# A change to a kernel

A Trainium2 kernel in raw Bass. Each change is traced through the code before it is run; then its result is given, and at the end why.

## The inputs

From the reference program:

~~~python
kernel_name = 'mk_adaln_ffn_d1_seqx_r4_560e10'
~~~

The reference program's inputs, by name, type and shape:

~~~text
x: float32 [16, 256, 256]
condB_zX: float32 [16]
condB_zY: float32 [16]
condB_zR: float32 [16]
L0_ffn_ln1_w: float32 [256]
L0_ffn_ln1_b: float32 [256]
L0_ffn_in_proj_w: float32 [768, 256]
L0_ffn_in_proj_b: float32 [768]
L0_ffn_out_proj_w: float32 [256, 256]
L0_ffn_out_proj_b: float32 [256]
L0_ffn_ln2_w: float32 [256]
L0_ffn_ln2_b: float32 [256]
L0_ffn_router_w: float32 [8, 256]
L0_ffn_w1: float32 [8, 256, 512]
L0_ffn_w2: float32 [8, 512, 256]
~~~

## The kernel

This version passes the check below. Parts that the changes do not touch are left out, as marked.

~~~python
from contextlib import ExitStack
import concourse.bass as bass
from concourse import mybir
P = 128
F32 = mybir.dt.float32
F32R = mybir.dt.float32r
BF16 = mybir.dt.bfloat16
I32 = mybir.dt.int32
U32 = mybir.dt.uint32
ALU = mybir.AluOpType
ACT = mybir.ActivationFunctionType
AX = mybir.AxisListType.X
EPS = 1e-5
def adaln_moe_block(nc, x, zX, zY, zR, ln1_w, ln1_b, in_w, in_b, out_w, out_b, ln2_w, ln2_b,
                    router_w, w1, w2, out):
    S, B, H = x.shape
    NH, D = 16, H // 16
# ... lines 18 to 24 stand in the diff
    NPV = 3
    ctx = ExitStack()
    with ctx:
        def sb(name, shape, dt=F32):
            return ctx.enter_context(nc.sbuf_tensor(name, shape, dt))
        def psum(name):
            return ctx.enter_context(nc.psum_tensor(name, [P, 512], F32))
        def sem(name):
            return ctx.enter_context(nc.semaphore(name))
        def pair(name):
# ... lines 35 to 48 stand in the diff
        wqkv = sb("wqkv", [P, HC, 3 * H])
# ... lines 50 to 64 left out
        qk_prod = sb("qk_prod", [P, 2, TP * H])
# ... lines 66 to 68 left out
        x1 = sb("x1", [P, 2, H])
# ... lines 70 to 83 stand in the diff
        xT_hi = sb("xT_hi", [P, HC, P], F32R)
# ... lines 85 to 87 left out
        y = sb("y", [P, 2, H])
# ... lines 89 to 103 stand in the diff
        w1raw = kv[:, 8:16, :]
# ... lines 105 to 107 left out
        gbuf = kv[:, 0:2 * NC, :].rearrange("p (i k) h -> p i k h", k=2)
# ... lines 109 to 135 stand in the diff
        @block.sync
        def _(sp):
            def col(a):
# ... lines 139 to 165 left out
            def stage_w1(e):
                if e >= 2:
                    sp.wait_ge(s["w1_lo_ready"], e - 1)
                sp.dma_start(w1raw[:, 4 * (e % 2):4 * (e % 2) + 4, :].rearrange("p (k u) h -> p k (u h)", k=HC),
                             w1[e].rearrange("(k p) f -> p k f", p=P)).then_inc(w1_staged[e % 2], 16)
            stage_w1(0)
# ... lines 172 to 195 stand in the diff
                if 2 <= g + 3 < E:
                    stage_w1(g + 3)
# ... lines 198 to 206 stand in the diff
                                 w2[e].rearrange("(k p) h -> p k h", p=P)).then_inc(s["w2_in"], 16)
# ... lines 208 to 243 stand in the diff
                if g >= NC:
                    sp.wait_ge(s["out_ready"], g - NC + 1)
                sp.dma_start(x1buf[:, i, :], x1_d[:, g, :]).then_inc(base_in[i], 16)
                sp.dma_start(xbuf[:, i, :], x[p, c * P:(c + 1) * P, :]).then_inc(base_in[i], 16)
            def combine_out(g):
                c, p = half_of(g)
# ... lines 250 to 269 stand in the diff
            for i in range(NC):
# ... lines 271 to 281 stand in the diff
                               pattern=[[-1, P]], channel_multiplier=1).then_inc(s["const_ready"], 1)
            pool.wait_ge(s["z_in"], 16 * 3)
            link(pool.tensor_tensor(alpha[:, 0, :], z[:, 0, :], z[:, 1, :], ALU.add))
            link(pool.tensor_scalar(alpha[:, 0, :], alpha[:, 0, :], -2.0, None, ALU.mult))
            link(pool.tensor_tensor(alpha[:, 0, :], alpha[:, 0, :], z[:, 2, :], ALU.add))
            pool.tensor_scalar(alpha[:, 1, :], z[:, 2, :], -1.0, None, ALU.mult).then_inc(s["alpha_ready"], 1)
            def later_constants():
                link(pool.memset(ones_b[:, :], 1.0))
# ... lines 290 to 297 stand in the diff
                    pool.wait_ge(s["bias_lo_in"], 16)
                pool.wait_ge(s["w1_hi_ready"], e + 1)
                part = slice(e * HC * F, (e + 1) * HC * F)
                pool.tensor_tensor(w1_lo[:, part], w1raw[:, 4 * (e % 2):4 * (e % 2) + 4, :].rearrange("p a h -> p (a h)"),
                                   w1_hi[:, part].bitcast(F32), ALU.subtract).then_inc(s["w1_lo_ready"], 1)
# ... lines 303 to 308 left out
            def diffuse(g):
# ... lines 310 to 314 left out
                pool.tensor_tensor(d, d, xud[:, i, 1, :], ALU.add).then_inc(s["du_ready"], 1)
            def deviation(g, k):
                pool.wait_ge(s[("stats1", "stats2")[k]], g + 1)
# ... lines 318 to 385 stand in the diff
            def flat(t):
# ... lines 387 to 421 left out
            def turned_in(j):
                act.wait_ge(s["x_tr"], j + 1)
                affine(xT, b_x, 1).then_inc(s["xT_sb"], 1)
                act.wait_ge(s["xT_sb"], j + 1)
                act.activation(flat(xT_hi), xT[:, :], ACT.Copy).then_inc(s["xT_hi_sb"], 1)
# ... lines 427 to 432 left out
            def store(j, i):
                act.wait_ge(s["y_sb"], j + 1)
                act.dma_start(ys_d[bass.ds(j * P, P), :], y[:, i, :]).then_inc(y_out[i], 16)
            def result(j):
                act.wait_ge(s["y_ready"], j + 1)
# ... lines 438 to 464 stand in the diff
                act.activation(q[:, g % 2, :], b_qk[:, 0:H], ACT.Copy).then_inc(s["qkv_sb"], 1)
                if p == 8:
                    act.wait_ge(s["w1_lo_ready"], E)
                if p == 0 and g > 0:
                    act.wait_ge(s["sc_ready"], g)
                act.activation(kv[:, p, :], b_qk[:, H:2 * H], ACT.Copy).then_inc(s["qkv_sb"], 1)
# ... lines 471 to 476 stand in the diff
                    if g - 1 >= 1:
                        act.wait_ge(s["o_ready"], g - 1)
                    act.activation(flat(aT), b_at[:, 0:H], ACT.Copy).then_inc(s["aT_sb"], 1)
                if g - 2 >= 0:
# ... lines 481 to 483 left out
                    affine(flat(h2T), b_tr, 1).then_inc(s["h2T_sb"], 1)
                if g == -3:
                    scale(0)
                    setup()
# ... lines 488 to 494 stand in the diff
                    act.activation(pr[:, 0:n], sc[:, 0:n], ACT.Exp, scale=SCALE).then_inc(s["exp_ready"], 1)
                if 0 < g + 3 < G:
                    scale(g + 3)
                if 0 <= g + 1 < G and not early:
# ... lines 499 to 505 stand in the diff
                        act.wait_ge(s["params_in"], 16 * 4)
                    if g + 2 >= 1:
                        act.wait_ge(s["qkv_ready"], g + 2)
# ... lines 509 to 538 stand in the diff
            def tick(ins):
                count[0] += 1
                ins.then_inc(s["dve_chain"], 1)
                return count[0]
            def need(n):
                dve.wait_ge(s["dve_chain"], n)
            def link(ins):
                need(tick(ins))
            def spread(col, n, m):
                return col.rearrange("p (n o) -> p n o", o=1).to_broadcast([P, n, m])
# ... lines 549 to 559 left out
            def low(j):
                dve.wait_ge(s["xT_hi_sb"], j + 1)
                dve.tensor_tensor(xT_lo[:, :, :].rearrange("p k b -> p (k b)"), xT[:, :],
                                  xT_hi[:, :, :].rearrange("p k b -> p (k b)").bitcast(F32), ALU.subtract).then_inc(s["xT_lo_sb"], 1)
            def result(j):
# ... lines 565 to 631 stand in the diff
                    d = du[:, (g + 2) % DU, :]
                    dve.wait_ge(s["du_ready"], g + 3)
                    st = tick(dve.bn_stats(small[:, 48:54], d))
# ... lines 635 to 640 left out
                if 0 <= g < G:
# ... lines 642 to 645 left out
                    made, summed = [], []
# ... lines 647 to 670 left out
                if 0 <= g < G:
                    need(summed[-1])
                    most = tick(dve.tensor_reduce(small[:, 0:NH], scv, AX, ALU.max))
# ... lines 674 to 689 left out
                if 0 <= g < G:
# ... lines 691 to 695 left out
                    def value_products(m):
                        t0, t1 = m * TP, min(T, m * TP + TP)
                        at = PIECES[g] + m
                        if at >= NPV:
                            dve.wait_ge(s["pv_used"], at - NPV + 1)
                        ins = dve.tensor_tensor(pv_prod[:, at % NPV, 0:(t1 - t0) * H].rearrange("p (t n d) -> p t n d", n=NH, d=D),
# ... lines 702 to 715 left out
                    last = value_products(0)
                    for m in range(1, NPIECE[g]):
                        if T - m * TP == 1 and last is not None:
                            add_pairs(m - 1, last)
                            last = None
                        this = value_products(m)
                        if last is not None:
                            add_pairs(m - 1, last)
                        last = this
                    if last is not None:
# ... lines 726 to 757 stand in the diff
            pe.wait_ge(s["const_ready"], 1)
            pe.wait_ge(s["win_in"], 16 * 3)
            for k in range(HC):
                for bank, t0 in (((b_x, b_h), (b_t, b_y))[k][0], 0), (((b_x, b_h), (b_t, b_y))[k][1], 4):
                    for t in range(4):
                        mm = pe.transpose(bank[:, t * P:(t + 1) * P], wraw[:, t0 + t, k * P:(k + 1) * P], ident[:, :])
                    mm.then_inc(s["wT_ready"], 1)
            for k in range(HC):
# ... lines 766 to 772 stand in the diff
                    mm = pe.transpose(b_x[:, k * P:(k + 1) * P], xin[:, i, k * P:(k + 1) * P], ident[:, :])
                mm.then_inc(s["x_tr"], 1)
            def expert(j):
                return pe.value_load(tab[0:1, bass.ds(j, 1)], min_val=0, max_val=E - 1)
# ... lines 777 to 789 left out
            def down(j, e):
# ... lines 791 to 793 left out
                for k in range(FC):
# ... lines 795 to 819 stand in the diff
                if g + 4 < G:
                    pe.wait_ge(s["hT_sb"], g + 5)
# ... lines 822 to 830 stand in the diff
                    if g - 2 >= 1:
                        pe.wait_ge(s["lg_sb"], g - 2)
# ... lines 833 to 843 left out
                if 0 <= g + 1 < G:
# ... lines 845 to 852 left out
                    for bank, a, b in ((b_qk, 0, 2 * H), (b_v, 2 * H, 3 * H)):
                        pe.matmul(bank[:, 0:b - a], ones_r[:, :], bias[:, a:b], start=True, stop=False)
# ... lines 855 to 862 stand in the diff
# ... lines 863 to 868 left out
                if 0 <= g < G:
# ... lines 870 to 872 left out
                    for m in range(NPIECE[g]):
                        at = PIECES[g] + m
                        n = rows_left(g, min(TP, T - m * TP))
                        pe.wait_ge(s["pv_piece"], at + 1)
                        for t in range(n):
                            for k in range(HC):
                                lo = t * H + k * P
                                mm = pe.matmul(b_at[:, k * P:(k + 1) * P], pv_prod[:, at % NPV, lo:lo + P], ident[:, :],
                                               start=(m == 0 and t == 0 and k == 0), stop=(m == NPIECE[g] - 1 and t == n - 1),
                                               skip_group_check=True)
# ... lines 883 to 916 stand in the diff
# ... lines 917 to 930 left out
~~~

## The check

Each version is built for the chip and then run in the instruction-level simulator with its race detector on. The run must end, and the outputs must be finite and agree with the reference within bounds. A version can fail by a data race, a semaphore race, a deadlock, NaN or inf, wrong values, a read of memory that it has not written, or a refusal by the build. The simulator fills memory that was never written with NaN and refuses most reads of bytes that still belong to an earlier tile.

## Change 1, to the kernel above

~~~diff
--- before.py
+++ after.py
@@ -18,7 +18,13 @@
     E, _, F = w1.shape
     HC, FC = H // P, F // P
     G = B // P * S
-    TILES = 2 * S + E - 1
+    ENDS = (12, 24, G)
+    GROUPS = [range(a, b) for a, b in zip((0,) + ENDS, ENDS)]
+    NG = len(GROUPS)
+    GMAX = max(len(r) for r in GROUPS)
+    NTILES = [2 * len(r) + E - 1 for r in GROUPS]
+    FIRST = [sum(NTILES[:r]) for r in range(NG + 1)]
+    ALL = FIRST[NG]
     SCALE = float(D) ** -0.5
     DU = 5
     TP = 4
@@ -35,14 +41,14 @@
             return [sem(f"{name}{i}") for i in range(2)]
         hn2_d = nc.dram_tensor("hn2_d", [P, G, H], F32).ap()
         x1_d = nc.dram_tensor("x1_d", [P, G, H], F32).ap()
-        xs_d = nc.dram_tensor("xs_d", [2 * TILES * P, H], F32).ap()
-        ys_d = nc.dram_tensor("ys_d", [2 * TILES * P, H], F32).ap()
+        xs_d = nc.dram_tensor("xs_d", [ALL * P, H], F32).ap()
+        ys_d = nc.dram_tensor("ys_d", [ALL * P, H], F32).ap()
         ident = sb("ident", [P, P])
         ones_r = sb("ones_r", [2, P], F32R)
         lower = sb("lower", [P, P], BF16)
         ones_b = sb("ones_b", [P, P], BF16)
-        iota_i = sb("iota_i", [P, TILES], I32)
-        iota_t = sb("iota_t", [P, TILES])
+        iota_i = sb("iota_i", [P, max(NTILES)], I32)
+        iota_t = sb("iota_t", [P, max(NTILES)])
         ln = sb("ln", [P, 4, HC])
         z = sb("z", [P, 3, S])
         alpha = sb("alpha", [P, 2, S])
@@ -70,14 +76,16 @@
         small = sb("small", [P, 64])
         mv = sb("mv", [P, 2, 2])
         rstd = sb("rstd", [P, 3])
-        logits = sb("logits", [P, S, E])
+        logits = sb("logits", [P, G, E])
+        gates = sb("gates", [P, G, 2])
         top8 = sb("top8", [P, G, 8])
-        idx8 = sb("idx8", [P, S, 8], U32)
-        idxf = sb("idxf", [P, S, 2])
+        idx8 = sb("idx8", [P, G, 8], U32)
+        idxf = sb("idxf", [P, 2, GMAX])
         smalli = sb("smalli", [P, 8], I32)
-        chosen = sb("chosen", [P, S * E], BF16)
-        slot = sb("slot", [P, 2, G], U32)
-        tab = sb("tab", [P, 2 * TILES], I32)
+        chosen = sb("chosen", [P, GMAX * E], BF16)
+        slot_row = sb("slot_row", [P, 2, G], U32)
+        tab = sb("tab", [P, ALL], I32)
+        zeros = sb("zeros", [P, H])
         rows = sb("rows", [P, 2, H])
         xin = sb("xin", [P, 2, H])
         xT = sb("xT", [P, HC * P])
@@ -89,15 +97,16 @@
         b_tr, b_qk, b_v, b_at, b_x, b_h, b_t, b_y = [psum(n) for n in
             ("b_tr", "b_qk", "b_v", "b_at", "b_x", "b_h", "b_t", "b_y")]
         names = """const_ready params_in z_in win_in bias_in wT_ready wT_sb wr_sb bias_split bias_lo_in alpha_ready
-            w1_hi_ready w1_lo_ready w2_in zero_ready zero_done
+            w1_hi_ready w1_lo_ready w2_in zero_ready
             sums_ready scaled du_ready stats1 stats2 rstd1 rstd2 xhat1 xhat2 hT_ready hT_sb h2T_ready h2T_sb
             qkv_ready qkv_sb sc_ready exp_ready pv_piece pv_used aT_sb o_ready x1_ready lg_ready lg_sb
-            rt_sub rt_exp rt_m rt_cum slots_ready
+            rt_sub rt_exp rt_m rt_cum rt_cum_sb slots_ready
             x_tr xT_sb xT_hi_sb xT_lo_sb h_ready gelu_done hT2_ready hmT_sb y_ready y_sb
             out_ready dve_chain pool_chain""".split()
         s = {n: sem(n) for n in names}
         w1_staged, x_in, x1_stored, hn2_stored, rows_in, scattered, xin_in, y_out = [pair(n) for n in
             ("w1_staged", "x_in", "x1_stored", "hn2_stored", "rows_in", "scattered", "xin_in", "y_out")]
+        zero_done = [sem(f"zero_done{i}") for i in range(NG)]
         NC = 4
         gathered, base_in, stored = [[sem(f"{n}{i}") for i in range(NC)] for n in ("gathered", "base_in", "stored")]
         wraw = kv[:, 0:8, :]
@@ -109,27 +118,37 @@
         x1buf = kv[:, 8:8 + NC, :]
         xbuf = kv[:, 12:12 + NC, :]
         obuf = kv[:, 16:16 + NC, :]
-        rt = qk_prod[:, 0, 0:4 * S * E].rearrange("p (a n) -> p a n", a=4)
         NPIECE = [(g % S) // TP + 1 for g in range(G)]
         PIECES = [sum(NPIECE[:g]) for g in range(G + 1)]
-        ROUTE0 = S + 1
-        SCATTER = {ROUTE0 + 1: range(0, 6), ROUTE0 + 2: range(6, 12), ROUTE0 + 3: range(12, S)}
-        PLACES = {2: (0, 2), 3: (0, 1, 3)}
+        NPLACES = 2 + S // TP
+        ROUTE = {GROUPS[r][-1] + 2: r for r in range(NG - 1)}
+        SCATTER = {}
+        for g, r in ROUTE.items():
+            for i, step in enumerate(GROUPS[r]):
+                SCATTER[g + 1 + i // NPLACES, i % NPLACES] = step
+        PLACES = {0: (), 1: (0,), 2: (0, 2), 3: (0, 1, 3), 4: (0, 1, 3, 4)}
+        COUNTS = dict(zip(range(S, G + 2), [2, 2, 2, 2, 2, 2, 3, 3, 3, 3, 3, 2, 4, 4, 4, 4, 1, 1]))
         SLOTS = {}
         at = -1
-        for g, k in zip(range(ROUTE0 + 4, G), [2, 2, 2, 3, 3, 3, 3, 3, 3, 3]):
+        for g, k in COUNTS.items():
             for place in PLACES[k]:
                 SLOTS[g, place] = at
                 at += 1
-        LEFT = range(at, TILES)
-        NPLACES = 2 + S // TP
+        LEFT = range(at, ALL)
+        TAIL = LEFT[2]
+        COMBINE = FIRST[NG - 1] + 2
+        def group_of(j):
+            return [r for r in range(NG) if j >= FIRST[r]][-1]
         QKV_EARLY = 6
-        ZT = 6
-        ZEROS = [(t, min(ZT, 2 * TILES - t)) for t in range(0, 2 * TILES, ZT)]
+        ZT = 5
+        ZEROS = [(t, min(ZT, FIRST[r + 1] - t), r) for r in range(NG) for t in range(FIRST[r], FIRST[r + 1], ZT)]
         ZERO_FROM = 2
-        W2_FROM = 8
+        W2_FROM = 6
         def rows_left(g, n):
             return n - n // 2 if g >= S else n
+        LOOPS = (ALL - 2 - (TAIL + 2)) // 2
+        def rt(i, n, k=1):
+            return qk_prod[:, 0, i * GMAX * E:(i * GMAX + k * n) * E]
         def half_of(g):
             return g // S, g % S
         block = ctx.enter_context(nc.Block())
@@ -172,24 +191,34 @@
             stage_w1(1)
             sp.wait_ge(s["bias_split"], 2)
             sp.dma_start(bias[1:2, :].bitcast(F32), blo.bitcast(F32)).then_inc(s["bias_lo_in"], 16)
-            def tile_in(j, i, waits=True):
-                if waits:
+            def tile_in(j):
+                if j in FIRST:
+                    for i in range(2):
+                        sp.wait_ge(scattered[i], 32 * len([g for g in range(ENDS[group_of(j)]) if g % 2 == i]))
+                if j >= 2:
                     sp.wait_ge(s["x_tr"], j - 1)
-                sp.dma_start(xin[:, i, :], xs_d[bass.ds(j * P, P), :]).then_inc(xin_in[i], 16)
+                sp.dma_start(xin[:, j % 2, :], xs_d[j * P:(j + 1) * P, :]).then_inc(xin_in[j % 2], 16)
             def rows_back(g):
                 i = g % 2
+                sp.wait_ge(hn2_stored[i], 16 * (g // 2 + 1))
                 if g >= 2:
                     sp.wait_ge(scattered[i], 32 * (g // 2))
                 sp.dma_start(rows[:, i, :], hn2_d[:, g, :]).then_inc(rows_in[i], 16)
-            def slot_at(g, place):
-                t = SLOTS.get((g, place))
-                if t == -1:
-                    for i in range(2):
-                        sp.wait_ge(scattered[i], 16 * S)
-                    tile_in(0, 0, False)
-                    tile_in(1, 1, False)
-                if t is not None and t + 3 < TILES:
-                    tile_in(t + 3, (t + 3) % 2)
+            def slot(j):
+                if j == -1:
+                    tile_in(0)
+                    tile_in(1)
+                if j + 3 < ALL:
+                    tile_in(j + 3)
+            def place(g, n):
+                if (g, n) in SLOTS:
+                    slot(SLOTS[g, n])
+                if (g, n) in SCATTER:
+                    step = SCATTER[g, n]
+                    if step == 0:
+                        rows_back(0)
+                        rows_back(1)
+                    rows_back(step + 2)
             for g in range(-3, G + 2):
                 if 2 <= g + 4 < G:
                     load(g + 4)
@@ -198,9 +227,9 @@
                 if 0 <= g - ZERO_FROM < len(ZEROS):
                     if g == ZERO_FROM:
                         sp.wait_ge(s["zero_ready"], 1)
-                    t, n = ZEROS[g - ZERO_FROM]
+                    t, n, r = ZEROS[g - ZERO_FROM]
                     sp.dma_start(xs_d[t * P:(t + n) * P, :].rearrange("(t p) h -> p t h", p=P),
-                                 rows[:, 0:1, :].to_broadcast([P, n, H])).then_inc(s["zero_done"], 16)
+                                 zeros[:, :].rearrange("p (o h) -> p o h", o=1).to_broadcast([P, n, H])).then_inc(zero_done[r], 16)
                 if 0 <= g - W2_FROM < E:
                     e = g - W2_FROM
                     sp.dma_start(w2_s[:, e * FC * H:(e + 1) * FC * H].rearrange("p (k h) -> p k h", k=FC),
@@ -208,36 +237,17 @@
                 if g - 2 >= 0:
                     sp.wait_ge(s["xhat2"], g - 1)
                     sp.dma_start(hn2_d[:, g - 2, :], hn[:, 1, g % 2, :]).then_inc(hn2_stored[g % 2], 16)
-                slot_at(g, 0)
+                place(g, 0)
                 if 0 <= g - 1 < G:
                     sp.wait_ge(s["x1_ready"], g)
                     sp.dma_start(x1_d[:, g - 1, :], x1[:, (g - 1) % 2, :]).then_inc(x1_stored[(g - 1) % 2], 16)
-                for r in SCATTER.get(g, ()):
-                    if r == 0:
-                        sp.wait_ge(s["zero_done"], 16 * len(ZEROS))
-                        for i in range(2):
-                            sp.wait_ge(hn2_stored[i], 16 * (S // 2))
-                    rows_back(r)
-                for place in range(1, NPLACES):
-                    slot_at(g, place)
-            for i in range(2):
-                sp.wait_ge(hn2_stored[i], 16 * S)
-            later = [t + 3 for t in LEFT if t + 3 < TILES]
-            for j in later[:3]:
-                tile_in(j, j % 2)
-            for r in range(S):
-                rows_back(S + r)
-                if r % 2 == 1 and later[3:]:
-                    j = later.pop(3)
-                    tile_in(j, j % 2)
-            for j in later[3:]:
-                tile_in(j, j % 2)
-            for i in range(2):
-                sp.wait_ge(scattered[i], 32 * S)
-            J = TILES
-            tile_in(J, J % 2)
-            tile_in(J + 1, (J + 1) % 2)
-            tile_in(J + 2, J % 2)
+                for n in range(1, NPLACES):
+                    place(g, n)
+            left = list(LEFT)
+            for step in GROUPS[NG - 1]:
+                if step + 2 < G:
+                    rows_back(step + 2)
+                slot(left.pop(0))
             def combine_in(g):
                 c, p = half_of(g)
                 i = g % NC
@@ -250,20 +260,15 @@
                 sp.wait_ge(s["out_ready"], g + 1)
                 sp.dma_start(out[p, c * P:(c + 1) * P, :], obuf[:, g % NC, :]).then_inc(stored[g % NC], 16)
             for i in range(2):
-                sp.wait_ge(x1_stored[i], 16 * S)
+                sp.wait_ge(x1_stored[i], 16 * (G // 2))
+            while left[0] < COMBINE:
+                slot(left.pop(0))
             sp.wait_ge(s["pv_piece"], PIECES[G])
             for g in range(NC):
                 combine_in(g)
-            for g in range(S):
-                with sp.Fori(0, 1) as n:
-                    for i in range(2):
-                        tile_in(n * 2 + (J + 3 + 2 * g + i), (J + 1 + i) % 2)
-                if g >= 1:
-                    combine_in(g - 1 + NC)
-                    combine_out(g - 1)
-            for t in range(2 * S + 3, TILES):
-                tile_in(J + t, (J + t) % 2)
-            for g in range(S - 1, G):
+            for g in range(G):
+                if left:
+                    slot(left.pop(0))
                 if g + NC < G:
                     combine_in(g + NC)
                 combine_out(g)
@@ -271,11 +276,11 @@
                 sp.wait_ge(stored[i], 16 * (G // NC))
         @block.gpsimd
         def _(pool):
-            n = [0]
+            links = [0]
             def link(ins):
-                n[0] += 1
+                links[0] += 1
                 ins.then_inc(s["pool_chain"], 1)
-                pool.wait_ge(s["pool_chain"], n[0])
+                pool.wait_ge(s["pool_chain"], links[0])
             link(pool.memset(rstd[:, 2:3], -0.5))
             link(pool.memset(ident[:, :], 0.0))
             pool.affine_select(out=ident[:, :], in_=ident[:, :], compare_op=ALU.not_equal, fill=1.0, base=0,
@@ -290,8 +295,8 @@
                 pool.affine_select(out=lower[:, :], in_=ones_b[:, :], compare_op=ALU.is_gt, fill=0.0, base=0,
                                    pattern=[[1, P]], channel_multiplier=-1).then_inc(s["const_ready"], 1)
                 pool.memset(ones_r[:, :].bitcast(F32), 1.0).then_inc(s["const_ready"], 1)
-                pool.memset(rows[:, 0, :], 0.0).then_inc(s["zero_ready"], 1)
-                link(pool.iota(iota_i[:, :], [[1, TILES]], base=0, channel_multiplier=0))
+                pool.memset(zeros[:, :], 0.0).then_inc(s["zero_ready"], 1)
+                link(pool.iota(iota_i[:, :], [[1, max(NTILES)]], base=0, channel_multiplier=0))
                 pool.tensor_copy(iota_t[:, :], iota_i[:, :]).then_inc(s["const_ready"], 1)
             def w1_low(e):
                 if e == E - 1:
@@ -318,68 +323,64 @@
                 link(pool.tensor_scalar(rstd[:, k:k + 1], mv[:, k, 1:2], EPS, None, ALU.add))
                 pool.tensor_tensor(rstd[:, k:k + 1], rstd[:, k:k + 1], rstd[:, 2:3], ALU.pow).then_inc(s[("rstd1", "rstd2")[k]], 1)
             def scatter(g):
+                for r in range(NG):
+                    if g == GROUPS[r][0]:
+                        pool.wait_ge(s["slots_ready"], r + 1)
+                        pool.wait_ge(zero_done[r], 16 * len([t for t in ZEROS if t[2] == r]))
                 pool.wait_ge(rows_in[g % 2], 16 * (g // 2 + 1))
                 for k in range(2):
-                    pool.indirect_dma_start(xs_d, bass.IndirectOffsetOnAxis(ap=slot[:, k, g:g + 1], axis=0),
+                    pool.indirect_dma_start(xs_d, bass.IndirectOffsetOnAxis(ap=slot_row[:, k, g:g + 1], axis=0),
                                             rows[:, g % 2, :], None).then_inc(scattered[g % 2], 16)
             def gather(g):
                 i = g % NC
                 if g >= NC:
                     pool.wait_ge(s["out_ready"], g - NC + 1)
                 for k in range(2):
-                    pool.indirect_dma_start(gbuf[:, i, k, :], None, ys_d[0:(g // S + 1) * TILES * P, :],
-                                            bass.IndirectOffsetOnAxis(ap=slot[:, k, g:g + 1], axis=0)).then_inc(gathered[i], 16)
+                    pool.indirect_dma_start(gbuf[:, i, k, :], None, ys_d[0:FIRST[[r for r in range(NG) if g in GROUPS[r]][0] + 1] * P, :],
+                                            bass.IndirectOffsetOnAxis(ap=slot_row[:, k, g:g + 1], axis=0)).then_inc(gathered[i], 16)
             def low(j):
                 pool.wait_ge(s["xT_hi_sb"], j + 1)
                 pool.tensor_tensor(xT_lo[:, :, :].rearrange("p k b -> p (k b)"), xT[:, :],
                                    xT_hi[:, :, :].rearrange("p k b -> p (k b)").bitcast(F32), ALU.subtract).then_inc(s["xT_lo_sb"], 1)
-            def slot_at(g, place):
-                t = SLOTS.get((g, place))
-                if t == -1:
+            def slot(j):
+                if j == -1:
                     low(0)
-                if t is not None:
-                    low(t + 2)
+                if j + 2 < ALL:
+                    low(j + 2)
+            def place(g, n):
+                if (g, n) in SLOTS:
+                    slot(SLOTS[g, n])
+                if (g, n) in SCATTER:
+                    scatter(SCATTER[g, n])
             for g in range(-3, G + 2):
                 if 0 <= g + 2 < G:
                     deviation(g + 2, 0)
                 if g + 3 < G:
                     neighbours(g + 3)
-                slot_at(g, 0)
+                place(g, 0)
                 if 0 <= g - 1 < G:
                     deviation(g - 1, 1)
-                slot_at(g, 1)
-                slot_at(g, 2)
+                place(g, 1)
+                place(g, 2)
                 if g + 3 < G:
                     diffuse(g + 3)
                 if g == -3:
                     later_constants()
                 if 0 <= g + 1 < E:
                     w1_low(g + 1)
-                if g == ROUTE0 + 1:
-                    pool.wait_ge(s["slots_ready"], 1)
-                    pool.wait_ge(s["zero_done"], 16 * len(ZEROS))
-                for place in range(3, NPLACES):
-                    slot_at(g, place)
-                for r in SCATTER.get(g, ()):
-                    scatter(r)
-            later = [t + 2 for t in LEFT if t + 2 < TILES]
-            for j in later[:3]:
-                low(j)
-            pool.wait_ge(s["slots_ready"], 2)
-            for r in range(S):
-                scatter(S + r)
-                if r % 2 == 1 and later[3:]:
-                    low(later.pop(3))
-            for j in later[3:]:
-                low(j)
-            pool.wait_ge(y_out[0], 16 * ((TILES + 1) // 2))
-            pool.wait_ge(y_out[1], 16 * (TILES // 2))
+                for n in range(3, NPLACES):
+                    place(g, n)
+            for j in LEFT:
+                if j < TAIL:
+                    slot(j)
+            for g in GROUPS[NG - 1]:
+                scatter(g)
             pool.wait_ge(s["pv_piece"], PIECES[G])
-            for g in range(S):
-                gather(g)
-            pool.wait_ge(y_out[0], 16 * TILES)
-            pool.wait_ge(y_out[1], 16 * TILES)
-            for g in range(S, G):
+            for g in range(G):
+                if g in (GROUPS[0][0], GROUPS[NG - 1][0]):
+                    n = FIRST[NG - 1] if g == 0 else ALL
+                    pool.wait_ge(y_out[0], 16 * ((n + 1) // 2))
+                    pool.wait_ge(y_out[1], 16 * (n // 2))
                 gather(g)
         @block.scalar
         def _(act):
@@ -438,27 +439,24 @@
                 if j >= 2:
                     act.wait_ge(y_out[j % 2], 16 * (j // 2))
                 act.activation(y[:, j % 2, :], b_y[:, 0:H], ACT.Copy).then_inc(s["y_sb"], 1)
-            def slot_of(t, c=0):
-                j = c * TILES + t
-                if t == -1:
-                    turned_in(j + 1)
-                if t >= 0:
+            def slot(j):
+                if j == -1:
+                    turned_in(0)
+                else:
                     turned_h(j)
-                if t >= 1 and c == 0:
+                if 0 <= j - 1 < TAIL:
                     result(j - 1)
-                if t + 1 < TILES:
+                if j + 1 < ALL:
                     gelu(j + 1)
-                if t >= 1:
+                if j >= 1:
                     store(j - 1, (j - 1) % 2)
-                if t + 2 < TILES:
+                if j + 2 < ALL:
                     turned_in(j + 2)
-                if t == TILES - 1:
-                    if c == 0:
-                        result(j)
+                if j == ALL - 1:
                     store(j, j % 2)
-            def slot_at(g, place):
-                if (g, place) in SLOTS:
-                    slot_of(SLOTS[g, place])
+            def place(g, n):
+                if (g, n) in SLOTS:
+                    slot(SLOTS[g, n])
             def queries_keys_values(g):
                 p = g % S
                 act.wait_ge(s["qkv_ready"], g + 1)
@@ -471,6 +469,11 @@
                 if p == 0 and g > 0:
                     act.wait_ge(s["pv_piece"], PIECES[g])
                 act.activation(kv[:, S + p, :], b_v[:, 0:H], ACT.Copy).then_inc(s["qkv_sb"], 1)
+            def odds(r):
+                n = len(GROUPS[r])
+                act.wait_ge(s["rt_sub"], r + 1)
+                act.activation(rt(1, n)[:, 0:2 * n], rt(1, n)[:, 0:2 * n], ACT.Exp)
+                act.activation(rt(0, n), rt(0, n), ACT.Exp).then_inc(s["rt_exp"], 1)
             for g in range(-3, G + 2):
                 if 0 <= g - 1 < G:
                     act.wait_ge(s["pv_used"], PIECES[g])
@@ -488,7 +491,7 @@
                 early = g >= 0 and QKV_EARLY <= g % S < S - 1
                 if early:
                     queries_keys_values(g + 1)
-                slot_at(g, 0)
+                place(g, 0)
                 if 0 <= g < G:
                     n = NH * (g % S + 1)
                     act.wait_ge(s["sc_ready"], g + 1)
@@ -499,7 +502,7 @@
                     queries_keys_values(g + 1)
                 if 0 <= g + 2 < E:
                     w1_high(g + 2)
-                slot_at(g, 1)
+                place(g, 1)
                 if 0 <= g + 2 < G:
                     act.wait_ge(s["hT_ready"], g + 3)
                     if g == -2:
@@ -509,30 +512,25 @@
                     affine(flat(hT), b_tr, 0).then_inc(s["hT_sb"], 1)
                 if g - 2 >= 0:
                     act.wait_ge(s["lg_ready"], g - 1)
-                    if (g - 2) == S:
-                        act.wait_ge(s["rt_sub"], 1)
-                    act.activation(logits[:, (g - 2) % S, :], b_tr[:, H:H + E], ACT.Copy).then_inc(s["lg_sb"], 1)
-                for place in range(2, NPLACES):
-                    slot_at(g, place)
-                if g == ROUTE0:
-                    act.wait_ge(s["rt_sub"], 1)
-                    act.activation(rt[:, 0, :], rt[:, 0, :], ACT.Exp).then_inc(s["rt_exp"], 1)
-            act.wait_ge(s["rt_sub"], 2)
-            act.activation(rt[:, 0, :], rt[:, 0, :], ACT.Exp).then_inc(s["rt_exp"], 1)
-            for t in LEFT:
-                slot_of(t)
-            slot_of(-1, 1)
-            slot_of(0, 1)
-            J = TILES
-            with act.Fori(0, (TILES - 3) // 2) as n:
+                    act.activation(logits[:, g - 2, :], b_tr[:, H:H + E], ACT.Copy).then_inc(s["lg_sb"], 1)
+                for n in range(2, NPLACES):
+                    place(g, n)
+                if g in ROUTE:
+                    odds(ROUTE[g])
+            for j in LEFT[:1]:
+                slot(j)
+            odds(NG - 1)
+            for j in range(LEFT[1], TAIL + 2):
+                slot(j)
+            with act.Fori(0, LOOPS) as n:
                 for i in range(2):
-                    j = n * 2 + (J + 1 + i)
+                    j = n * 2 + (TAIL + 2 + i)
                     turned_h(j)
-                    store(j - 1, (J + i) % 2)
                     gelu(j + 1)
+                    store(j - 1, (TAIL + 1 + i) % 2)
                     turned_in(j + 2)
-            slot_of(TILES - 2, 1)
-            slot_of(TILES - 1, 1)
+            for j in range(TAIL + 2 + 2 * LOOPS, ALL):
+                slot(j)
         @block.vector
         def _(dve):
             count = [0]
@@ -565,67 +563,84 @@
                 dve.wait_ge(s["y_ready"], j + 1)
                 dve.wait_ge(y_out[j % 2], 16 * (j // 2))
                 dve.tensor_copy(y[:, j % 2, :], b_y[:, 0:H]).then_inc(s["y_sb"], 1)
-            def slot_of(t):
-                j = TILES + t
-                if t == -1:
-                    low(j + 1)
-                if t + 2 < TILES:
+            def slot(j):
+                if j + 2 < ALL:
                     low(j + 2)
-                if t >= 0:
-                    result(j)
-            def route(c):
-                A, Bv, Cv, Dv = [rt[:, i, :].rearrange("p (g e) -> p g e", e=E) for i in range(4)]
-                col = small[:, 0:S]
-                link(dve.tensor_reduce(col, logits[:, :, :], AX, ALU.max))
-                dve.tensor_tensor(A, logits[:, :, :], spread(col, S, E), ALU.subtract).then_inc(s["rt_sub"], 1)
-                dve.wait_ge(s["rt_exp"], c + 1)
+                result(j)
+            def top(g):
+                dve.wait_ge(s["lg_sb"], g + 1)
+                n = tick(dve.max(top8[:, g, :], logits[:, g, :]))
+                return n, g
+            def top_index(n_g):
+                n, g = n_g
+                need(n)
+                return tick(dve.max_index(idx8[:, g, :], top8[:, g, :], logits[:, g, :]))
+            def route(r, last):
+                g0, n = GROUPS[r][0], len(GROUPS[r])
+                g1 = g0 + n
+                oh = rt(0, n, 2).rearrange("p (k g e) -> p k g e", k=2, e=E)
+                both = rt(2, n, 2)
+                cum, tot, Cv, Dv = [x.rearrange("p (g e) -> p g e", e=E) for x in
+                                    (both[:, 0:n * E], both[:, n * E:2 * n * E], rt(4, n), rt(5, n))]
+                need(last)
+                link(dve.tensor_copy(idxf[:, :, 0:n].rearrange("p k g -> p g k"), idx8[:, g0:g1, 0:2]))
+                io = iota_t[:, 0:E].rearrange("p (o e) -> p o e", o=1).to_broadcast([P, n, E])
+                for k in range(2):
+                    last = dve.tensor_tensor(oh[:, k], io, idxf[:, k, 0:n].rearrange("p (g o) -> p g o", o=1).to_broadcast([P, n, E]),
+                                             ALU.is_equal)
+                link(last)
+                dve.tensor_tensor(chosen[:, 0:n * E].rearrange("p (g e) -> p g e", e=E), oh[:, 0], oh[:, 1],
+                                  ALU.add).then_inc(s["rt_m"], 1)
+                dve.wait_ge(s["rt_cum"], r + 1)
+                dve.tensor_copy(both, b_tr[:, 0:2 * n * E]).then_inc(s["rt_cum_sb"], 1)
+                dve.wait_ge(s["rt_cum_sb"], r + 1)
+                src, dst, step = tot, Cv, 1
+                while step < n:
+                    dve.tensor_copy(dst[:, 0:step, :], src[:, 0:step, :])
+                    link(dve.tensor_tensor(dst[:, step:n, :], src[:, step:n, :], src[:, 0:n - step, :], ALU.add))
+                    src, dst, step = dst, (Dv if dst is Cv else Cv), 2 * step
+                ones, nt, endt, first = [small[:, 8 * i:8 * i + 8] for i in range(4)]
+                nti = smalli[:, 0:8]
+                link(dve.tensor_scalar(nti, src[:, n - 1, :], float(P - 1), None, ALU.add))
+                dve.memset(ones, 1.0)
+                last = tick(dve.tensor_scalar(nti, nti, 7, None, ALU.arith_shift_right))
+                link(dve.tensor_tensor(dst, src, tot, ALU.subtract))
+                dve.tensor_copy(nt, nti)
+                link(dve.tensor_tensor(dst, dst, cum, ALU.add))
+                link(dve.tensor_tensor_scan(endt, ones, nt, 0.0, ALU.mult, ALU.add))
+                tiles = NTILES[r]
+                tt = qk_prod[:, 1, 0:tiles * E].rearrange("p (t e) -> p t e", e=E)
+                te = qk_prod[:, 1, tiles * E:tiles * (E + 1)]
+                last = tick(dve.tensor_tensor(first, endt, nt, ALU.subtract))
+                made = tick(dve.tensor_tensor(tt, spread(iota_t[:, 0:tiles], tiles, E),
+                                              endt.rearrange("p (o e) -> p o e", o=1).to_broadcast([P, tiles, E]), ALU.is_ge))
+                need(last)
+                last = tick(dve.tensor_scalar(first, first, float(P), float(FIRST[r] * P), ALU.mult, ALU.add))
+                need(made)
+                made = tick(dve.tensor_reduce(te, tt, AX, ALU.add))
+                need(last)
+                last = tick(dve.tensor_tensor(dst, dst, first.rearrange("p (o e) -> p o e", o=1).to_broadcast([P, n, E]), ALU.add))
+                need(made)
+                made = tick(dve.tensor_scalar(te, te, float(E - 1), None, ALU.min))
+                need(last)
+                for k in range(2):
+                    last = tick(dve.tensor_tensor(oh[:, k], oh[:, k], dst, ALU.mult))
+                need(made)
+                dve.tensor_copy(tab[:, FIRST[r]:FIRST[r + 1]], te)
+                need(last)
+                link(dve.tensor_reduce(idxf[:, :, 0:n], oh, AX, ALU.add))
+                dve.tensor_copy(slot_row[:, :, g0:g1], idxf[:, :, 0:n]).then_inc(s["slots_ready"], 1)
+                lg, most = logits[:, g0:g1, :], top8[:, g0:g1, 0:1]
+                A = rt(0, n).rearrange("p (g e) -> p g e", e=E)
+                g2 = rt(1, n)[:, 0:2 * n].rearrange("p (g k) -> p g k", k=2)
+                col = rt(5, n)[:, 0:n]
+                dve.wait_ge(s["slots_ready"], r + 1)
+                dve.tensor_tensor(g2, top8[:, g0:g1, 0:2], most.to_broadcast([P, n, 2]), ALU.subtract)
+                dve.tensor_tensor(A, lg, most.to_broadcast([P, n, E]), ALU.subtract).then_inc(s["rt_sub"], 1)
+                dve.wait_ge(s["rt_exp"], r + 1)
                 link(dve.tensor_reduce(col, A, AX, ALU.add))
                 link(dve.reciprocal(col, col))
-                link(dve.tensor_tensor(A, A, spread(col, S, E), ALU.mult))
-                for g in range(S):
-                    last = dve.max(top8[:, c * S + g, :], A[:, g, :])
-                link(last)
-                for g in range(S):
-                    last = dve.max_index(idx8[:, g, :], top8[:, c * S + g, :], A[:, g, :])
-                link(last)
-                link(dve.tensor_copy(idxf[:, :, :], idx8[:, :, 0:2]))
-                io = iota_t[:, 0:E].rearrange("p (o e) -> p o e", o=1).to_broadcast([P, S, E])
-                for k, oh in ((0, A), (1, Bv)):
-                    last = dve.tensor_tensor(oh, io, idxf[:, :, k:k + 1].to_broadcast([P, S, E]), ALU.is_equal)
-                link(last)
-                dve.tensor_tensor(chosen[:, :].rearrange("p (g e) -> p g e", e=E), A, Bv, ALU.add).then_inc(s["rt_m"], 1)
-                dve.wait_ge(s["rt_cum"], c + 1)
-                bank = (b_x, b_tr)[c]
-                cum, tot = [bank[:, i * S * E:(i + 1) * S * E].rearrange("p (g e) -> p g e", e=E) for i in range(2)]
-                link(dve.tensor_copy(Cv, tot))
-                src, dst, step = Cv, Dv, 1
-                while step < S:
-                    dve.tensor_copy(dst[:, 0:step, :], src[:, 0:step, :])
-                    link(dve.tensor_tensor(dst[:, step:S, :], src[:, step:S, :], src[:, 0:S - step, :], ALU.add))
-                    src, dst, step = dst, src, 2 * step
-                ones, nt, endt, first = [small[:, 8 * i:8 * i + 8] for i in range(4)]
-                nti = smalli[:, 0:8]
-                link(dve.tensor_scalar(nti, src[:, S - 1, :], float(P - 1), None, ALU.add))
-                link(dve.tensor_scalar(nti, nti, 7, None, ALU.arith_shift_right))
-                dve.memset(ones, 1.0)
-                link(dve.tensor_copy(nt, nti))
-                link(dve.tensor_tensor_scan(endt, ones, nt, 0.0, ALU.mult, ALU.add))
-                link(dve.tensor_tensor(first, endt, nt, ALU.subtract))
-                link(dve.tensor_scalar(first, first, float(P), float(c * TILES * P), ALU.mult, ALU.add))
-                link(dve.tensor_tensor(dst, src, tot, ALU.subtract))
-                link(dve.tensor_tensor(dst, dst, cum, ALU.add))
-                link(dve.tensor_tensor(dst, dst, first.rearrange("p (o e) -> p o e", o=1).to_broadcast([P, S, E]), ALU.add))
-                for k, oh in ((0, A), (1, Bv)):
-                    link(dve.tensor_tensor(oh, oh, dst, ALU.mult))
-                    link(dve.tensor_reduce(idxf[:, :, k], oh, AX, ALU.add))
-                    link(dve.tensor_copy(slot[:, k, c * S:(c + 1) * S], idxf[:, :, k]))
-                tt = qk_prod[:, 1, 0:TILES * E].rearrange("p (t e) -> p t e", e=E)
-                te = qk_prod[:, 1, TILES * E:TILES * (E + 1)]
-                link(dve.tensor_tensor(tt, spread(iota_t[:, :], TILES, E),
-                                       endt.rearrange("p (o e) -> p o e", o=1).to_broadcast([P, TILES, E]), ALU.is_ge))
-                link(dve.tensor_reduce(te, tt, AX, ALU.add))
-                link(dve.tensor_scalar(te, te, float(E - 1), None, ALU.min))
-                dve.tensor_copy(tab[:, c * TILES:(c + 1) * TILES], te).then_inc(s["slots_ready"], 1)
+                link(dve.tensor_tensor(gates[:, g0:g1, :], g2, spread(col, n, 2), ALU.mult))
             for g in range(-3, G + 2):
                 T = g % S + 1
                 if 0 <= g + 2 < G:
@@ -726,32 +741,34 @@
                         add_pairs(NPIECE[g] - 1, last)
                 if 0 <= g - 1 < G:
                     unit(x1[:, (g - 1) % 2, :], g - 1, 1)
-                if g == ROUTE0:
-                    dve.wait_ge(s["const_ready"], 4)
-                    dve.wait_ge(s["lg_sb"], S)
-                    route(0)
-            dve.wait_ge(s["lg_sb"], G)
-            route(1)
-            slot_of(-1)
-            slot_of(0)
+                if 0 <= g - 2 < G:
+                    last = top_index(top(g - 2))
+                if g in ROUTE:
+                    if ROUTE[g] == 0:
+                        dve.wait_ge(s["const_ready"], 4)
+                    route(ROUTE[g], last)
+            route(NG - 1, last)
             def combine(g):
                 i = g % NC
                 dve.wait_ge(base_in[i], 32 * (g // NC + 1))
                 link(dve.tensor_tensor(x1buf[:, i, :], x1buf[:, i, :], xbuf[:, i, :], ALU.add))
                 dve.wait_ge(gathered[i], 32 * (g // NC + 1))
-                link(dve.scalar_tensor_tensor(out=x1buf[:, i, :], in0=gbuf[:, i, 0, :], scalar=top8[:, g, 0:1],
+                link(dve.scalar_tensor_tensor(out=x1buf[:, i, :], in0=gbuf[:, i, 0, :], scalar=gates[:, g, 0:1],
                                               in1=x1buf[:, i, :], op0=ALU.mult, op1=ALU.add))
                 if g >= NC:
                     dve.wait_ge(stored[i], 16 * (g // NC))
-                dve.scalar_tensor_tensor(out=obuf[:, i, :], in0=gbuf[:, i, 1, :], scalar=top8[:, g, 1:2],
+                dve.scalar_tensor_tensor(out=obuf[:, i, :], in0=gbuf[:, i, 1, :], scalar=gates[:, g, 1:2],
                                          in1=x1buf[:, i, :], op0=ALU.mult, op1=ALU.add).then_inc(s["out_ready"], 1)
-            for g in range(S):
-                for t in range(2 * g + 1, 2 * g + 3):
-                    slot_of(t)
-                combine(g)
-            for t in range(2 * S + 1, TILES):
-                slot_of(t)
-            for g in range(S, G):
+            left = list(range(TAIL, ALL))
+            while left[0] < COMBINE:
+                slot(left.pop(0))
+            for g in range(G):
+                if g < GROUPS[NG - 1][0]:
+                    while left and left[0] <= COMBINE + g:
+                        slot(left.pop(0))
+                else:
+                    while left:
+                        slot(left.pop(0))
                 combine(g)
         @block.tensor
         def _(pe):
@@ -766,7 +783,7 @@
                 mm = pe.transpose(b_at[:, k * E:(k + 1) * E], wrraw[:, k * P:(k + 1) * P], ident[0:E, 0:E])
             mm.then_inc(s["wT_ready"], 1)
             def turn_in(j, i, loads):
-                pe.wait_ge(xin_in[i], 16 * loads)
+                pe.wait_ge(xin_in[i], loads * 16)
                 if not (isinstance(j, int) and j == 0):
                     pe.wait_ge(s["xT_sb"], j)
                 for k in range(HC):
@@ -795,25 +812,26 @@
                     mm = pe.matmul(b_y[:, 0:H], hmT[:, k * P:(k + 1) * P], w2_s[:, bass.ds(e * (FC * H) + k * H, H)],
                                    start=(k == 0), stop=(k == FC - 1))
                 mm.then_inc(s["y_ready"], 1)
-            def slot_of(t, c=0):
-                j = c * TILES + t
-                if t == -1:
-                    pe.wait_ge(s["slots_ready"], c + 1)
-                    if c == 0:
-                        pe.wait_ge(s["w1_lo_ready"], E)
-                        pe.wait_ge(s["w2_in"], 16 * E)
-                    turn_in(j + 1, (j + 1) % 2, (j + 1) // 2 + 1)
-                if t + 1 < TILES:
-                    e_next = expert(j + 1)
-                if t >= 0:
+            def next_expert(j):
+                if j in FIRST:
+                    pe.wait_ge(s["slots_ready"], group_of(j) + 1)
+                return expert(j)
+            def slot(j):
+                if j == -1:
+                    pe.wait_ge(s["w1_lo_ready"], E)
+                    pe.wait_ge(s["w2_in"], 16 * E)
+                    turn_in(0, 0, 1)
+                if j + 1 < ALL:
+                    e_next = next_expert(j + 1)
+                if j >= 0:
                     turn_h(j)
-                if t + 1 < TILES:
+                if j + 1 < ALL:
                     up(j + 1, e_next)
-                if t >= 0:
+                if j >= 0:
                     e = expert(j)
-                if t + 2 < TILES:
+                if j + 2 < ALL:
                     turn_in(j + 2, (j + 2) % 2, (j + 2) // 2 + 1)
-                if t >= 0:
+                if j >= 0:
                     down(j, e)
             def router(g):
                 pe.wait_ge(s["h2T_sb"], g + 1)
@@ -822,9 +840,15 @@
                 for k in range(HC):
                     mm = pe.matmul(b_tr[:, H:H + E], h2T[:, k, :], wr[:, k * E:(k + 1) * E], start=(k == 0), stop=(k == HC - 1))
                 mm.then_inc(s["lg_ready"], 1)
-            def slot_at(g, place):
-                if (g, place) in SLOTS:
-                    slot_of(SLOTS[g, place])
+            def place(g, n):
+                if (g, n) in SLOTS:
+                    slot(SLOTS[g, n])
+            def count_tokens(r):
+                n = len(GROUPS[r])
+                pe.wait_ge(s["rt_m"], r + 1)
+                pe.matmul(b_tr[:, 0:n * E], lower[:, :], chosen[:, 0:n * E], start=True, stop=True)
+                pe.matmul(b_tr[:, n * E:2 * n * E], ones_b[:, :], chosen[:, 0:n * E], start=True, stop=True).then_inc(s["rt_cum"], 1)
+                pe.wait_ge(s["rt_cum_sb"], r + 1)
             for g in range(-2, G + 2):
                 if g - 2 >= 0:
                     pe.wait_ge(s["xhat2"], g - 1)
@@ -855,8 +879,8 @@
                         for k in range(HC):
                             mm = pe.matmul(bank[:, 0:b - a], hT[:, k, :], wqkv[:, k, a:b], start=False, stop=(k == HC - 1))
                     mm.then_inc(s["qkv_ready"], 1)
-                slot_at(g, 0)
-                slot_at(g, 1)
+                place(g, 0)
+                place(g, 1)
                 if 0 <= g + 2 < G:
                     pe.wait_ge(s["xhat1"], g + 3)
                     if g - 2 >= 0:
@@ -883,34 +907,26 @@
                         mm.then_inc(s["pv_used"], 1)
                         if m == 0 and g - 2 >= 0:
                             router(g - 2)
-                        slot_at(g, 2 + m)
+                        place(g, 2 + m)
                 if g - 2 >= 0 and g >= G:
                     router(g - 2)
-                if g == ROUTE0:
-                    pe.wait_ge(s["rt_m"], 1)
-                    pe.matmul(b_x[:, 0:S * E], lower[:, :], chosen[:, :], start=True, stop=True)
-                    pe.matmul(b_x[:, S * E:2 * S * E], ones_b[:, :], chosen[:, :], start=True, stop=True).then_inc(s["rt_cum"], 1)
-            for t in LEFT[:2]:
-                slot_of(t)
-            pe.wait_ge(s["rt_m"], 2)
-            pe.matmul(b_tr[:, 0:S * E], lower[:, :], chosen[:, :], start=True, stop=True)
-            pe.matmul(b_tr[:, S * E:2 * S * E], ones_b[:, :], chosen[:, :], start=True, stop=True).then_inc(s["rt_cum"], 1)
-            for t in LEFT[2:]:
-                slot_of(t)
-            slot_of(-1, 1)
-            slot_of(0, 1)
-            J = TILES
-            with pe.Fori(0, (TILES - 3) // 2) as n:
+                if g in ROUTE:
+                    count_tokens(ROUTE[g])
+            slot(LEFT[0])
+            count_tokens(NG - 1)
+            for j in range(LEFT[1], TAIL + 2):
+                slot(j)
+            with pe.Fori(0, LOOPS) as n:
                 for i in range(2):
-                    j = n * 2 + (J + 1 + i)
+                    j = n * 2 + (TAIL + 2 + i)
                     e_next = expert(j + 1)
                     turn_h(j)
                     up(j + 1, e_next)
                     e = expert(j)
-                    turn_in(j + 2, (J + 1 + i) % 2, n + ((J + 3 + i) // 2 + 1))
+                    turn_in(j + 2, (TAIL + i) % 2, n + ((TAIL + 4 + i) // 2 + 1))
                     down(j, e)
-            slot_of(TILES - 2, 1)
-            slot_of(TILES - 1, 1)
+            for j in range(TAIL + 2 + 2 * LOOPS, ALL):
+                slot(j)
 _INS = ["x", "condB_zX", "condB_zY", "condB_zR", "L0_ffn_ln1_w", "L0_ffn_ln1_b", "L0_ffn_in_proj_w",
         "L0_ffn_in_proj_b", "L0_ffn_out_proj_w", "L0_ffn_out_proj_b", "L0_ffn_ln2_w", "L0_ffn_ln2_b",
         "L0_ffn_router_w", "L0_ffn_w1", "L0_ffn_w2"]
~~~

### Trace

1. The hunks in order.
- Header: two halves become `GROUPS`, with `NTILES`, `FIRST`, `ALL`.
- Buffers: `logits` and `idx8` grow; `gates` and `zeros` are new, and `slot` becomes `slot_row`; `tab` and the DRAM tensors `xs_d`/`ys_d` are resized.
- Semaphores: `rt_cum_sb` and one `zero_done` per group.
- Schedule: `ROUTE`, `SCATTER`, `COUNTS`, `SLOTS`, `LEFT`, `TAIL`, `COMBINE`, `ZEROS`, `LOOPS`, `rt`.
- sync: `tile_in`, `rows_back`, `place`, a tail loop interleaving `rows_back` with `slot`, then combine.
- gpsimd: `scatter`, `gather`, `slot`, tail order.
- scalar: `slot`, `odds`, loop base.
- vector: `top`, `top_index`, new `route`, `slot` from `TAIL` on, combine with `gates`.
- tensor: `next_expert`, `slot`, `count_tokens` in `b_tr`, loop base.

2. Constants. `COUNTS` has 18 entries for `range(S, G + 2)`, which fits S = 16, G = 32. Groups are 0..11, 12..23, 24..31. With E = 8, `NTILES` = 31, 31, 23, `FIRST` = 0, 31, 62, 85 and `ALL` = 85. The counts sum to 12 + 15 + 2 + 16 + 2 = 47, so `SLOTS` holds -1..45. Then `LEFT` = 46..84, `TAIL` = 48, `COMBINE` = 64, `LOOPS` = 33 // 2 = 16. A group of 12 steps makes at most 24 full tiles plus 7 partial ones, 31 in all, so the tile bound holds.

3. Zeros. `ZEROS` has 7, 7 and 5 entries, issued at g = 2..20. Group 0 ends at g = 8 and is waited for at g = 14; group 1 ends at g = 15, waited for at 26. Each semaphore is waited for at its group's full total, so no partial increments can be mistaken. `zeros` is filled by Pool before `zero_ready`. This closes.

4. Can the first scatters lock? `ROUTE` = {13: 0, 25: 1}; `SCATTER` puts steps 0..5 at g = 14, 6..11 at 15, 12..17 at 26, 18..23 at 27. At (14, 0) sync issues `rows_back(0)`, `rows_back(1)`, then `rows_back(2)`, which waits `scattered[0] >= 32`. Pool runs `scatter(0)` at (14, 0) after `slots_ready` 1, which `route(0)` raises at the end of vector's g = 13. PE's and Act's shares are also at the end of g = 13. Step 11 issues `rows_back(13)` at g = 15, after that iteration stored `hn2_d[:, 13]`. This closes.

5. Middle trip, (26, 0): sync does `slot(23)`, loading tile 26, then `rows_back(14)`, which needs `scatter(12)`. Pool does `low(25)` and then `scatter(12)`. Tile 25 was loaded by sync's `slot(22)` at g = 25, so `low(25)` can be served. `tile_in(31)` comes in `slot(28)` at (28, 0) and waits 32 * 12 on each `scattered`; Pool has issued those scatters by g = 27. This closes.

6. `b_tr` in `count_tokens`: PE writes columns 0..191 after `rt_m`. Vector reaches `rt_m` only after `lg_sb` for g-2, hence after Act's logits read. PE then waits `rt_cum_sb`, so vector's PSUM read is over before the next write to that bank. No bank collision appears here.

7. Scratch: `rt` reaches 6 * 12 * 8 = 576 of 1024 columns; `te` ends at 31 * 9 = 279. The prefix sum alternates `Cv` and `Dv` from `tot` with a link per step. `chosen` is rewritten for group 1 only after `rt_cum` of group 0. `rt_exp` sits on the second of Act's two exps; the Trainium skill's PSUM page states that ScalarE's queue is strict FIFO. That sentence alone does not establish a separate completion edge for the first exp, but no printed line shows an overlap either. Left as a small residual doubt.

8. Handover of `low` and `result`. Pool's last `low` is `slot(47)` giving `low(49)`; vector's first is `slot(48)` giving `low(50)` and `result(48)`. Act's last result is 47 from `0 <= j - 1 < TAIL`. The counts join. In the loops, j = 50 gives `turn_in(52, 0, 27)`, and 52 // 2 + 1 = 27; the last j is 81 and slots 82..84 follow. This closes.

9. Tail of sync. After the main loop the last tile loaded is 45 + 3 = 48. The new loop reads
`for step in GROUPS[NG - 1]:` / `rows_back(step + 2)` / `slot(left.pop(0))`.
First trip: step = 24, so `rows_back(26)` comes before `slot(46)`, which loads tile 49. Inside `rows_back(26)`: `sp.wait_ge(scattered[i], 32 * (g // 2))` with i = 0 is 32 * 13 = 416. Even scatters 0..22 number 12 and give 384. The missing 32 can come only from `scatter(24)`.

10. Can Pool reach `scatter(24)`? Its tail reads `for j in LEFT: if j < TAIL: slot(j)` and only then `for g in GROUPS[NG - 1]: scatter(g)`. Slots 46 and 47 mean `low(48)` and `low(49)`. `low(49)` begins with `pool.wait_ge(s["xT_hi_sb"], 50)`.

11. Who raises `xT_hi_sb` to 50? Act's `turned_in(49)`, in Act's `slot(47)`, waits `act.wait_ge(s["x_tr"], 50)`. That increment is PE's `turn_in(49, 1, 25)` in PE's `slot(47)`, which waits `pe.wait_ge(xin_in[i], loads * 16)`: `xin_in[1]` at 400. Odd tiles 1..47 give 24 loads, 384. The 25th is tile 49, issued by sync's `slot(46)`, which stands behind the wait of step 9.

12. Is there another loader of tile 49 or an earlier `scatter(24)`? `SCATTER` covers only groups 0 and 1, and `tile_in` is called only from `slot`. Neither escape exists. The removed code loaded `later[:3]` before its first `rows_back` of the tail, which is what served Pool's leading `low` calls. The cycle is sync -> Pool -> Act -> PE -> sync. It rests on `TAIL = LEFT[2]`: Pool's second left slot always needs tile `LEFT[0] + 3`, whatever the counts.

13. Remaining places. `rows` row 24 and 25 are loaded at g = 27, so row availability does not alter the cycle. `route(2)` does not depend on Pool's tail, so it completes and only `scatter` remains unissued. `gather` bounds use `FIRST[r + 1]`, and the combine waits on `y_out` at 31 * 16 each for 62 tiles, consistent. SBUF growth is a few KiB and the full total cannot be formed from the printed lines.

14. Weighing: the cycle is met on every schedule, at the start of the tail. The doubt of step 7 and the unformed space total are merely possible and would come earlier, but neither has a line that shows a fault. The forecast is a hang with sync waiting for `scattered[0]` at 416, Pool for `xT_hi_sb` at 50, and PE for `xin_in[1]` at 400.

Verdict before the run: it deadlocks (chance of passing: 3 in 100).

### Result

The version deadlocked.

~~~text
DeadlockException: Deadlock detected!
simulate(): machine quiescent with 11 timeline(s) still parked — deadlock:
  Core 0: PL waits for ACT, ACT waits for PE, PE waits for SP, SP waits for PL.
  The program has branches, so an instruction said to be still to come may never run.
  Core 0: PL is stuck at I-1778 (TensorTensor, kernel.py:343): xT_hi_sb (Sem147) is 49 and must be >= 50. ACT I-3577 (Activation, kernel.py:427) would add 1, but comes 2 instructions after I-3574, where ACT is stuck; 5 more instructions would add to it.
  Core 0: ACT is stuck at I-3574 (Activation, kernel.py:403): x_tr (Sem145) is 49 and must be >= 50. PE I-11146 (Matmult, kernel.py:790) would add 1, but comes 2 instructions after I-11144, where PE is stuck; 5 more instructions would add to it.
  Core 0: PE is stuck at I-11144 (EventSemaphore, just before kernel.py:790): xin_in1 (Sem171) is 384 and must be >= 400. SP I-574 (DMACopy, kernel.py:200) would add 16, but comes 1 instruction after I-572, where SP is stuck; 17 more instructio
~~~

## Trying a fix

Steps 9 to 12 found this fault. PL at xT_hi_sb 49 of 50 is `low(49)`, ACT at x_tr 49 of 50 is `turned_in(49)`, and PE at xin_in1 384 of 400 lacks tile 49. The cut message omits SP's wait. Tile 49 has to be issued before `rows_back(26)`.

~~~diff
--- before.py
+++ after.py
@@ -246,7 +246,7 @@
             left = list(LEFT)
             for step in GROUPS[NG - 1]:
+                slot(left.pop(0))
                 if step + 2 < G:
                     rows_back(step + 2)
-                slot(left.pop(0))
             def combine_in(g):
                 c, p = half_of(g)
~~~

`slot(46)` now loads tile 49 and needs only x_tr 48, so `low(49)` ends and Pool reaches `scatter(24)`, which serves `rows_back(26)`. Tiles 50 to 56 need no scatter of the last group, and tile 62 is still loaded after every `rows_back`. No buffer or count changes. The loops from j = 50 and the combine have not run yet; their counts agree as recounted, but an unseen race there remains the main risk. Chance of passing: 87 in 100.

The patched version passed the check.

The run confirms that loading tile 49 ahead of `rows_back(26)` ends the deadlock and that the loops from j = 50 and the combine then run to the end; the patched version was not run on a chip. The swap cures the fault. `rows_back(27)`, for one, now stands behind the `x_tr` wait of `slot(47)`. Issuing `scatter(24)` before Pool's `slot(47)` would be another place; it was not tested.

## Why change 1 failed

The rule is that a queue runs its waits in program order, so a load behind a wait cannot serve an engine that needs that load before it can meet that wait. It comes from sync's own instruction stream: `tile_in` for tile 49 stood behind `rows_back(26)`. Before the change the tail issued the tiles of `later[:3]` ahead of its first `rows_back`, which served Pool's leading `low` calls.

A chip would hang as well (not run): the waits are real semaphore waits in each engine's own instruction stream, and no increment outside the cycle can meet them.

The trace in hindsight. Steps 9 to 12 decided it, and they hold. Step 2's bound of 31 tiles is right, but its split is not: 31 tiles arise as 23 full and 8 partial ones, since 24 full tiles leave no rows over.

Step 7 left open whether the first exp in `odds` is complete when `rt_exp` rises, and step 13 left the SBUF total unformed. Both versions were built and simulated, so the build had room. The patched version keeps both exps as they are and the check raised nothing on them; that settles nothing about the chip. The run of the patched version showed no second fault.

To carry over. When a change rewrites the tail after a software-pipelined loop on several queues, list the last tile loaded and the first items that each queue still demands, and check that the loading queue issues those tiles before any wait that the consuming queue satisfies only after it has consumed them.
